# A change to a kernel

A Trainium2 kernel in Tile. Each change is traced through the code before it is run; then its result is given, and at the end why.

## The inputs

From the reference program:

~~~python
kernel_name = 'mk_perceiver_d2_seqx_r2_13f1aa'
~~~

The reference program's inputs, by name, type and shape:

~~~text
x: float32 [16, 64, 512]
ctx_1024: float32 [16, 1601, 512]
mask_Bx1xSxS2_bk1: bool [16, 1, 64, 1601]
L0_xattn_w_sim: float32 [1536]
L0_xattn_b_sim: float32 [1]
L0_xattn_W_qv: float32 [2048, 512]
L0_xattn_b_qv: float32 [512]
L0_attn_Wq: float32 [512, 512]
L0_attn_bq: float32 [512]
L0_attn_Wk: float32 [512, 512]
L0_attn_bk: float32 [512]
L0_attn_Wv: float32 [512, 512]
L0_attn_bv: float32 [512]
L0_attn_Wo: float32 [512, 512]
L0_attn_bo: float32 [512]
L0_ffn_router_w: float32 [512, 8]
L0_ffn_router_b: float32 [8]
L0_ffn_routed_w1: float32 [8, 512, 256]
L0_ffn_routed_w3: float32 [8, 512, 256]
L0_ffn_routed_w2: float32 [8, 256, 512]
L0_ffn_shared_w1: float32 [2, 512, 256]
L0_ffn_shared_w3: float32 [2, 512, 256]
L0_ffn_shared_w2: float32 [2, 256, 512]
L1_xattn_Wq: float32 [512, 512]
L1_xattn_bq: float32 [512]
L1_xattn_Wk: float32 [512, 512]
L1_xattn_bk: float32 [512]
L1_xattn_Wv: float32 [512, 512]
L1_xattn_bv: float32 [512]
L1_xattn_Wo: float32 [512, 512]
L1_xattn_bo: float32 [512]
L1_attn_Wq: float32 [512, 512]
L1_attn_Wk: float32 [512, 512]
L1_attn_Wv: float32 [512, 512]
L1_attn_lq1: float32 [16]
L1_attn_lq2: float32 [16]
L1_attn_lk1: float32 [16]
L1_attn_lk2: float32 [16]
L1_attn_Wo: float32 [512, 512]
L1_attn_bo: float32 [512]
L1_attn_ln1_g: float32 [512]
L1_attn_ln1_b: float32 [512]
L1_attn_ln2_g: float32 [512]
L1_attn_ln2_b: float32 [512]
L1_attn_W1: float32 [2048, 512]
L1_attn_b1: float32 [2048]
L1_attn_W2: float32 [512, 2048]
L1_attn_b2: float32 [512]
L1_ffn_w1: float32 [2048, 512]
L1_ffn_conv_w: float32 [2048, 1, 3]
L1_ffn_conv_b: float32 [2048]
L1_ffn_w2: float32 [512, 2048]
~~~

## The kernel

This version passes the check below. Parts that the changes do not touch are left out, as marked.

~~~python
import math
from contextlib import ExitStack
import concourse.bass as bass
import concourse.tile as tile
from concourse import mybir
from concourse.bass import ds, ts
from concourse.masks import make_identity
from concourse._compat import with_exitstack
F32 = mybir.dt.float32
U8 = mybir.dt.uint8
BF16 = mybir.dt.bfloat16
AF = mybir.ActivationFunctionType
ALU = mybir.AluOpType
AX = mybir.AxisListType
PSUM = bass.MemoryType.PSUM
P = 128
B, S, D, S2 = 16, 64, 512, 1601
NT = B * S // P
NH = 2
TH = NT // NH
NC = D // P
KT = [(k * P, min(P, S2 - k * P)) for k in range((S2 + P - 1) // P)]
KN = [(n * 512, min(512, S2 - n * 512)) for n in range((S2 + 511) // 512)]
NEXP, NSH, FFE = 8, 2, 256
FF = 2048
NF = FF // P
HX, HDX = 16, 32
HA, DA = 16, 16
LAMBDA_INIT = 0.8 - 0.6 * math.exp(-0.3)
# ... lines 30 to 32 left out
_COLS = {}
_n = 0
for _name, _w in (
    ("sim_w1", NC), ("sim_w2", NC), ("sim_w3", NC), ("a0_bq", NC), ("a0_bk", NC),
    ("x1_bq", NC), ("x1_bk", NC), ("x1_bv", NC), ("ln1_g", NC), ("ln1_b", NC),
    ("ln2_g", NC), ("ln2_b", NC), ("b1", NF), ("conv_b", NF), ("conv_w", 3 * NF),
):
    _COLS[_name] = (_n, _w)
    _n += _w
NCOLS = _n
_ROWS = {n: i for i, n in enumerate(("b_qv", "a0_bv", "a0_bo", "x1_bo", "a1_bo", "a1_b2"))}
# ... lines 44 to 51 stand in the diff
    r = pool.tile([P, D], F32, tag="row_" + name, name="row_" + name, bufs=1)
    i = _ROWS[name]
    g.nc.sync.dma_start(out=r, in_=g.rows[i : i + 1, :].to_broadcast([P, D]))
    return r
def col(g, name, i):
    at, n = _COLS[name]
    return g.cols[:, at + i : at + i + 1]
def mm(g, tag="mm"):
    return g.ps.tile([P, 512], F32, tag=tag, name="ps_" + tag, bufs=g.psbufs[tag])
def evac(g, out, in_):
    g.turn ^= 1
    if g.turn:
        g.nc.scalar.copy(out, in_)
    else:
        g.nc.vector.tensor_copy(out, in_)
# ... lines 67 to 74 left out
def ln_stats(g, pool, tiles):
    nc = g.nc
    n = len(tiles)
    mv = pool.tile([P, n, 2], F32, tag=f"ln_mv{n}", name="ln_mv")
    for i, t in enumerate(tiles):
        st = pool.tile([P, 6], F32, tag="ln_st", name="ln_st")
        nc.vector.bn_stats(st, t)
        nc.vector.bn_aggr(mv[:, i, :], st)
    return mv, rstd_of(g, pool, mv[:, :, 1], n)
def ln_apply(g, out, in_, stats, i):
    mv, r = stats
    g.nc.vector.tensor_scalar(
        out, in_, mv[:, i, 0:1], r[:, i : i + 1], ALU.subtract, ALU.mult
    )
def transpose4(g, src):
    pt = mm(g, tag="tp").rearrange("p (c x) -> p c x", c=NC)
    for c in range(NC):
        g.nc.tensor.transpose(pt[:, c, :], src[:, ts(c, P)], g.ident)
    return pt
def norm_half(g, small, upool, tpool, h, keep=False):
    stats = ln_stats(g, small, [g.x[t] for t in range(h * TH, (h + 1) * TH)])
    uT = tpool.tile([P, NC, 512], F32, tag="uT", name="uT")
    us = []
    for i in range(TH):
        u = upool.tile([P, D], F32, tag="u", name="u")
        ln_apply(g, u, g.x[h * TH + i], stats, i)
        evac(g, uT[:, :, ts(i, P)], transpose4(g, u))
        us.append(u)
    return us, uT
def mm_k(g, out, lhs, rhs, n=NC):
    for c in range(n):
        g.nc.tensor.matmul(out, lhsT=lhs(c), rhs=rhs(c), start=(c == 0), stop=(c == n - 1))
def softmax_rows(g, small, p):
    nc = g.nc
    negm = small.tile([P, 1], F32, tag="negm", name="negm")
    nc.vector.tensor_reduce(negm, p, AX.X, ALU.max, negate=True)
    rs = small.tile([P, 1], F32, tag="rs", name="rs")
    nc.scalar.activation(p, p, AF.Exp, bias=negm, accum_out=rs)
    nc.vector.reciprocal(rs, rs)
    return negm, rs
def load_ctx_T(g, pool, b, n):
    k0, w = KN[n]
    tag = "ctxT" if w == 512 else "ctxT_tail"
    t = pool.tile([P, NC, w], F32, tag=tag, name=tag, bufs=None if w == 512 else 2)
    g.nc.sync.dma_start(
        out=t, in_=g.ctx_T[b, :, k0 : k0 + w].rearrange("(c p) k -> p c k", p=P)
    )
    return t
def transpose_keys(g, pool, p):
# ... lines 124 to 131 stand in the diff
            out.append(pT[:kw, j, :])
        kw = min(P, w)
        evac(g, pT[:kw, :blocks, :], pt[:kw, :blocks, :])
    return out
def residual(g, small, t, ps, row):
    tmp = small.tile([P, D], F32, tag="res", name="res")
    g.nc.vector.tensor_tensor(tmp, ps, row, ALU.add)
    g.nc.gpsimd.tensor_tensor(g.x[t], g.x[t], tmp, ALU.add)
def l0_xattn(g, d):
    nc, tc = g.nc, g.tc
    with ExitStack() as es:
        pool = lambda n, k, **kw: es.enter_context(tc.tile_pool(name=n, bufs=k, **kw))
        one = pool("x0_one", 1)
# ... lines 145 to 153 stand in the diff
        bsim = g.misc[:, 8:9]
        wqv = []
        same = one.tile([P, P], F32, tag="same", name="same")
        nc.gpsimd.memset(same, 0.0)
        nc.gpsimd.memset(same[0:S, 0:S], 1.0)
        nc.gpsimd.memset(same[S:P, S:P], 1.0)
# ... lines 160 to 166 stand in the diff
                    encW[:, c, :], encT[:, c, :], col(g, "sim_w3", c), col(g, "sim_w2", c),
                    ALU.mult, ALU.add,
                )
            hqT = tpool.tile([P, NC, 512], F32, tag="hqT", name="hqT", bufs=1)
            mcol = small.tile([P, TH], F32, tag="mcol", name="mcol")
            def similarity(i):
                t = h * TH + i
                p = ppool.tile([P, S2], F32, tag="p", name="p")
                for n, (k0, w) in enumerate(KN):
                    ps = mm(g)
                    cT = [load_ctx_T(g, kpool, 2 * t + j, n) for j in range(2)]
                    for c in range(NC):
                        for j in range(2):
                            nc.tensor.matmul(
                                ps[ts(j, S), :w],
                                lhsT=encW[:, c, ds(i * P + j * S, S)], rhs=cT[j][:, c, :],
# ... lines 183 to 191 left out
                negm, rs = softmax_rows(g, small, p)
# ... lines 193 to 196 left out
            def attended(i, p, rs):
                t = h * TH + i
                pT = transpose_keys(g, ptpool, p)
                po = mm(g, tag="acc")
                for n, (k0, w) in enumerate(KN):
                    kb = (w + P - 1) // P
                    kw = min(P, w)
# ... lines 204 to 252 left out
            for i in range(TH):
                t = h * TH + i
                eT, qT = encT[:, :, ts(i, P)], hqT[:, :, ts(i, P)]
# ... lines 256 to 265 left out
                nc.vector.tensor_tensor(f3, eT, pc, ALU.mult)
                po = mm(g, tag="acc")
                feats = (eT, qT, f2, f3)
                mm_k(
                    g, po,
                    lambda k: feats[k // NC][:, k % NC, :],
                    lambda k: wqv[k // NC][:, k % NC, :],
                    n=4 * NC,
                )
                residual(g, spool, t, po, brow)
def l0_attn(g, d):
    nc, tc = g.nc, g.tc
    with ExitStack() as es:
        pool = lambda n, k, **kw: es.enter_context(tc.tile_pool(name=n, bufs=k, **kw))
        one = pool("a0_one", 1)
        small = pool("a0_small", 4)
        upool = pool("a0_u", 3)
# ... lines 283 to 289 stand in the diff
        nc.gpsimd.affine_select(
            out=causal, in_=causal, compare_op=ALU.is_ge, fill=-1e30, base=0,
            pattern=[[-1, P]], channel_multiplier=1,
        )
        nc.gpsimd.memset(causal[S:P, 0:S], -1e30)
        for h in range(NH):
            _, uT = norm_half(g, small, upool, tpool, h)
            qT = tpool.tile([P, NC, 512], F32, tag="qT", name="qT")
            kT = tpool.tile([P, NC, 512], F32, tag="kT", name="kT")
            for f in range(NC):
                ps = mm(g)
                mm_k(g, ps, lambda c: wq[:, c, ts(f, P)], lambda c: uT[:, c, :])
                nc.vector.tensor_scalar(
                    qT[:, f, :], ps, col(g, "a0_bq", f), float(D) ** -0.5, ALU.add, ALU.mult
                )
                ps = mm(g)
                mm_k(g, ps, lambda c: wk[:, c, ts(f, P)], lambda c: uT[:, c, :])
                nc.scalar.activation(kT[:, f, :], ps, AF.Identity, bias=col(g, "a0_bk", f))
            vs = []
# ... lines 309 to 314 left out
            ps_, os_ = [], []
            for i in range(TH):
# ... lines 317 to 324 left out
                ps_.append((p, softmax_rows(g, small, p)[1]))
            for i, (p, rs) in enumerate(ps_):
                pt = mm(g, tag="tp")
                nc.tensor.transpose(pt[:, :P], p, g.ident)
                pT = spool.tile([P, P], F32, tag="pT", name="pT")
                nc.scalar.copy(pT, pt[:, :P])
                po = mm(g, tag="acc")
                nc.tensor.matmul(po, lhsT=pT, rhs=vs[i], start=True, stop=True)
                o = spool.tile([P, D], F32, tag="o", name="o", bufs=TH)
                nc.scalar.activation(o, po, AF.Copy, scale=rs)
                os_.append(o)
            for i, o in enumerate(os_):
                oT = spool.tile([P, NC, P], F32, tag="oT", name="oT")
                evac(g, oT, transpose4(g, o))
                py = mm(g, tag="acc")
                mm_k(g, py, lambda c: oT[:, c, :], lambda c: wo[:, c, :])
# ... lines 341 to 346 stand in the diff
        small = pool("f0_small", 2)
        upool = pool("f0_u", 3)
        tpool = pool("f0_t", 2)
        w2pool = pool("f0_w2", 4)
        spool = pool("f0_s", 3)
        rw = one.tile([P, NC, NEXP], F32, tag="rw", name="rw")
        nc.sync.dma_start(out=rw, in_=d["router_w"])
        before = one.tile([P, NEXP, NEXP], F32, tag="before", name="before")
        nc.gpsimd.memset(before, 0.0)
        for e in range(1, NEXP):
# ... lines 357 to 359 left out
        for h in range(NH):
            _, uT = norm_half(g, small, upool, tpool, h)
            uTs.append(uT)
            ps = mm(g, tag="tp")
            pl = ps[:, : TH * NEXP].rearrange("p (t e) -> p t e", t=TH)
# ... lines 365 to 392 left out
        for e in range(NEXP + NSH):
# ... lines 394 to 398 left out
            w2 = w2pool.tile([P, FFE // P, D], F32, tag="w2", name="w2")
            nc.sync.dma_start(out=w2, in_=d["e_w2"][e].rearrange("(c p) n -> p c n", p=P))
            for h in range(NH):
                hT = spool.tile([P, FFE // P, 512], F32, tag="hT", name="hT")
                for f in range(FFE // P):
                    ps1 = mm(g)
                    mm_k(g, ps1, lambda c: w13[:, 0, c, ts(f, P)], lambda c: uTs[h][:, c, :])
                    ps3 = mm(g)
                    mm_k(g, ps3, lambda c: w13[:, 1, c, ts(f, P)], lambda c: uTs[h][:, c, :])
                    si = spool.tile([P, 512], F32, tag="si", name="si")
                    nc.scalar.activation(si, ps1, AF.Silu)
                    nc.vector.tensor_tensor(hT[:, f, :], si, ps3, ALU.mult)
                for i in range(TH):
                    t = h * TH + i
                    po = mm(g, tag="acc")
                    mm_k(
                        g, po, lambda c: hT[:, c, ts(i, P)], lambda c: w2[:, c, :],
                        n=FFE // P,
                    )
                    if e < NEXP:
                        nc.vector.scalar_tensor_tensor(
                            g.x[t], po, gates[h][:, i, e : e + 1], g.x[t], ALU.mult, ALU.add
# ... lines 421 to 520 stand in the diff
        def finish(b, po, rs8):
            t, hb = divmod(b, 2)
            pt = mm(g, tag="tp")
            nc.tensor.transpose(pt[:NP, :P], rs8, g.ident)
            rsT = small.tile([NP, P], F32, tag="rsT", name="rsT")
            nc.vector.tensor_copy(rsT, pt[:NP, :P])
            pr = mm(g, tag="tp")
            for f in range(NC):
                for j in range(2):
                    nc.tensor.matmul(
# ... lines 531 to 540 stand in the diff
                rows = ts(r, HDX)
                nc.vector.tensor_tensor(
                    oT[rows, :, ts(hb, S)], pv[rows, :, r % 2, :], rb[rows], ALU.mult
# ... lines 544 to 673 stand in the diff
                att, att, m.unsqueeze(2).to_broadcast([P, 32, 32]), ALU.subtract
            )
            nc.scalar.activation(att, att, AF.Exp)
# ... lines 677 to 692 stand in the diff
            nc.vector.tensor_scalar(big, big, 1.0, None, ALU.max)
# ... lines 694 to 700 stand in the diff
            nc.vector.scalar_tensor_tensor(inv, inv, EPS, inv, ALU.mult, ALU.mult)
            nc.vector.scalar_tensor_tensor(r, r, 1.0 / 32, inv, ALU.mult, ALU.add)
            nc.vector.tensor_scalar(r, r, 1e-6, None, ALU.max)
            nc.scalar.activation(r, r, AF.Sqrt)
            nc.vector.reciprocal(r, r)
            nc.vector.scalar_tensor_tensor(
                big, big, 2.0**-64 * math.sqrt(32.0), r, ALU.mult, ALU.is_lt
# ... lines 708 to 764 stand in the diff
        pool = lambda n, k, **kw: es.enter_context(tc.tile_pool(name=n, bufs=k, **kw))
        one = pool("f1_one", 1)
        small = pool("f1_small", 4)
        upool = pool("f1_u", 3)
# ... lines 769 to 776 stand in the diff
            for k, w in enumerate(ws):
                nc.vector.tensor_reduce(
                    part[:, k : k + 1], w, AX.XY, ALU.add, apply_absolute_value=True
                )
            ps = mm(g, tag="tp")
            nc.tensor.matmul(ps[:, :4], lhsT=g.ones, rhs=part, start=True, stop=True)
            inv = one.tile([P, 1], F32, tag="inv" + name, name="inv")
            nc.vector.tensor_reduce(inv, ps[:, :4], AX.X, ALU.add)
            nc.vector.tensor_scalar(inv, inv, 1.0 / (D * FF), EPS, ALU.mult, ALU.max)
            sc = one.tile([P, 1], F32, tag="sc" + name, name="sc")
            nc.vector.reciprocal(sc, inv)
            out = []
            for k, w in enumerate(ws):
                wb = one.tile([P, NC, 512], BF16, tag=f"b{name}{k}", name="wb")
                nc.vector.tensor_scalar(w, w, sc, 1.0, ALU.mult, ALU.min)
                nc.vector.tensor_scalar(w, w, -1.0, MAGIC, ALU.max, ALU.add)
# ... lines 793 to 812 left out
        w1, inv1 = ternary("w1T")
        w2, inv2 = ternary("w2T")
        for h in range(NH):
            stats = ln_stats(g, small, [g.x[h * TH + i] for i in range(TH)])
            uT = tpool.tile([P, NC, 512], BF16, tag="uT", name="uT")
            amax = small.tile([P, TH], F32, tag="amax1", name="amax1")
            us = []
# ... lines 820 to 841 left out
            for f in range(NF):
# ... lines 843 to 848 left out
                hs = spool.tile([P, nb, S], F32, tag="hs", name="hs")
# ... lines 850 to 876 left out
            qT = hpool.tile([P, NF, 512], BF16, tag="qT", name="qT")
            for f in range(NF):
                nc.gpsimd.tensor_tensor(sT[:, f, :], sT[:, f, :], scb, ALU.mult)
                nc.vector.tensor_scalar(qT[:, f, :], sT[:, f, :], MAGIC, MAGIC, ALU.add, ALU.subtract)
            for i in range(TH):
                t = h * TH + i
                po = mm(g, tag="acc")
                mm_k(
                    g, po, lambda f: qT[:, f, ts(i, P)],
                    lambda f: w2[f // 4][:, f % 4, :], n=NF,
                )
                o = spool.tile([P, D], F32, tag="out", name="o")
                nc.vector.scalar_tensor_tensor(
                    o, po, inv[:, i : i + 1], g.x[t], ALU.mult, ALU.add
                )
                nc.sync.dma_start(out=out[ts(t, P), :], in_=o)
def start(ctx, tc, d):
    nc = tc.nc
    g = Ctx()
# ... lines 896 to 902 stand in the diff
    for t in range(NT):
        xt = const.tile([P, D], F32, tag=f"x{t}", name="xt")
        nc.sync.dma_start(out=xt, in_=d["x"][ts(t, P), :])
        g.x.append(xt)
    g.ident = const.tile([P, P], F32, tag="ident", name="ident")
    make_identity(nc, g.ident)
    g.ones = const.tile([P, P], F32, tag="ones", name="ones")
    nc.gpsimd.memset(g.ones, 1.0)
    g.cols = const.tile([P, NCOLS], F32, tag="cols", name="cols")
    nc.sync.dma_start(out=g.cols, in_=d["cols"])
    g.misc = const.tile([P, NMISC], F32, tag="misc", name="misc")
    nc.sync.dma_start(out=g.misc, in_=d["misc"].to_broadcast([P, NMISC]))
    return g
@with_exitstack
def perceiver_kernel(ctx: ExitStack, tc: tile.TileContext, d: dict, out: bass.AP):
    g = start(ctx, tc, d)
# ... lines 919 to 926 stand in the diff
    def columns(v):
        return np.asarray(v).reshape(-1, P).T
    a = {}
    a["x"] = np.asarray(i["x"]).reshape(B * S, D)
    a["ctx"] = np.asarray(i["ctx_1024"])
    a["ctx_T"] = a["ctx"].transpose(0, 2, 1)
    a["mask"] = np.asarray(i["mask_Bx1xSxS2_bk1"]).reshape(B, S, S2)
    w_sim = np.asarray(i["L0_xattn_w_sim"])
    conv_w = np.asarray(i["L1_ffn_conv_w"]).reshape(NF, P, 3).transpose(1, 0, 2)
    parts = {
        "sim_w1": columns(w_sim[:D]), "sim_w2": columns(w_sim[D : 2 * D]),
        "sim_w3": columns(w_sim[2 * D :]),
        "a0_bq": columns(i["L0_attn_bq"]), "a0_bk": columns(i["L0_attn_bk"]),
        "x1_bq": columns(i["L1_xattn_bq"]), "x1_bk": columns(i["L1_xattn_bk"]),
        "x1_bv": columns(i["L1_xattn_bv"]),
        "ln1_g": columns(i["L1_attn_ln1_g"]), "ln1_b": columns(i["L1_attn_ln1_b"]),
# ... lines 943 to 993 left out
~~~

## The check

Each version is built for the chip and then run in the instruction-level simulator with its race detector on. The run must end, and the outputs must be finite and agree with the reference within bounds. A version can fail by a data race, a semaphore race, a deadlock, NaN or inf, wrong values, a read of memory that it has not written, or a refusal by the build. The simulator fills memory that was never written with NaN and refuses most reads of bytes that still belong to an earlier tile. Tile gives a tile its slot at its first write; tiles of one tag take their slots in the order in which the code first writes them, while other ready work may be reordered; a deadlock over slots is found when the kernel is built. The race detector takes semaphore waits and drains, with what follows from them, as order. Queue order serves between TensorE's matmuls and transposes, except in the row-tile case below; on another engine it does not order a compute instruction's write after an earlier compute instruction's read, whatever the distance. It also counts as data races, when nothing orders them, two engines on one PSUM bank and 32-partition quadrant, reads included; two matmuls from different row tiles of one tiling mode into one bank and quadrant; and two Pool instructions in which different Q7 cores both read or both write the same 16 partitions, the cores being counted from each operand's start partition. A wait on an engine's compute instruction covers its earlier compute instructions. Most reads of SBUF or PSUM bytes last written under another tensor's name are refused, padding included.

## Change 1, to the kernel above

~~~diff
--- before.py
+++ after.py
@@ -44,8 +44,8 @@
 NMISC = 8 + 1 + 4 * DA
 class Ctx:
     pass
-def load_unit(g, src):
-    w = g.wpool.tile([P, NC, 512], F32, tag="w", name="w")
+def load_unit(g, src, pool=None):
+    w = (pool or g.wpool).tile([P, NC, 512], F32, tag="w", name="w")
     g.nc.sync.dma_start(out=w, in_=src.rearrange("(c p) n -> p c n", p=P))
     return w
 def load_row(g, pool, name):
@@ -124,8 +124,9 @@
     out = []
     for n, (k0, w) in enumerate(KN):
         pt = mm(g, tag="tp").rearrange("p (c x) -> p c x", c=4)
-        pT = pool.tile([P, 4, P], F32, tag="pT", name="pT")
         blocks = (w + P - 1) // P
+        tag = "pT" if blocks > 1 else "pT_tail"
+        pT = pool.tile([P, blocks, P], F32, tag=tag, name="pT", bufs=None if blocks > 1 else 2)
         for j in range(blocks):
             kw = min(P, w - j * P)
             g.nc.tensor.transpose(pt[:kw, j, :], p[:, k0 + j * P : k0 + j * P + kw], g.ident)
@@ -145,9 +146,9 @@
         small = pool("x0_small", 4)
         upool = pool("x0_u", TH + 2)
         tpool = pool("x0_t", 2)
-        kpool = pool("x0_k", 7)
+        kpool = pool("x0_k", 6)
         ppool = pool("x0_p", 2)
-        ptpool = pool("x0_pt", 5)
+        ptpool = pool("x0_pt", 4)
         fpool = pool("x0_f", 2)
         spool = pool("x0_s", 1)
         brow = load_row(g, one, "b_qv")
@@ -160,7 +161,7 @@
         for h in range(NH):
             enc, encT = norm_half(g, small, upool, tpool, h)
             if not wqv:
-                wqv = [load_unit(g, d["W_qv"][ts(k, 512), :]) for k in range(4)]
+                wqv = [load_unit(g, d["W_qv"][ts(k, 512), :], own) for k, own in enumerate((None,) * 3 + (one,))]
             encW = one.tile([P, NC, 512], F32, tag="encW", name="encW")
             for c in range(NC):
                 nc.vector.tensor_scalar(
@@ -283,7 +284,8 @@
         tpool = pool("a0_t", 2)
         vpool = pool("a0_v", TH + 2)
         spool = pool("a0_s", 3)
-        wq, wk, wv, wo = (load_unit(g, d["a0_W" + n]) for n in "qkvo")
+        wq, wk, wv = (load_unit(g, d["a0_W" + n]) for n in "qkv")
+        wo = load_unit(g, d["a0_Wo"], one)
         bv, bo = load_row(g, one, "a0_bv"), load_row(g, one, "a0_bo")
         causal = one.tile([P, P], F32, tag="causal", name="causal")
         nc.gpsimd.memset(causal, 0.0)
@@ -341,6 +343,8 @@
                 residual(g, spool, h * TH + i, py, bo)
 def l0_ffn(g, d):
     nc, tc = g.nc, g.tc
+    for w, n in ((g.wk, "k"), (g.wv, "v")):
+        nc.sync.dma_start(out=w, in_=d["x1_W" + n].rearrange("(c p) n -> p c n", p=P))
     with ExitStack() as es:
         pool = lambda n, k, **kw: es.enter_context(tc.tile_pool(name=n, bufs=k, **kw))
         one = pool("f0_one", 1)
@@ -421,100 +425,126 @@
                         )
                     else:
                         nc.vector.tensor_tensor(g.x[t], po, g.x[t], ALU.add)
-def l1_xattn(g, d):
+KC = [(0, 384), (384, 384), (768, 384), (1152, 449)]
+def l1_layer(g, d):
     nc, tc = g.nc, g.tc
-    wq, wk, wv, wo = (load_unit(g, d["x1_W" + n]) for n in "qkvo")
+    wk, wv = g.wk, g.wv
+    NP = HX // 2
     with ExitStack() as es:
         pool = lambda n, k, **kw: es.enter_context(tc.tile_pool(name=n, bufs=k, **kw))
-        one = pool("x1_one", 1)
-        small = pool("x1_small", 4)
-        bo = load_row(g, one, "x1_bo")
+        one = pool("l1_one", 1)
+        small = pool("l1_small", 2)
+        cpool = pool("x1_c", 3)
+        kpool = pool("x1_k", 6)
+        vpool = pool("x1_v", 16)
+        mpool = pool("x1_m", 1)
+        ppool = pool("x1_p", 4)
+        ptpool = pool("x1_pt", 6)
+        spool = pool("x1_s", 1)
+        apool = pool("a1_s", 1)
+        prod = pool("a1_prod", 2)
+        x1bo = load_row(g, one, "x1_bo")
+        a1bo, b2 = load_row(g, one, "a1_bo"), load_row(g, one, "a1_b2")
         parity = one.tile([P, 2], F32, tag="parity", name="parity")
         nc.gpsimd.memset(parity, 0.0)
         for r in range(4):
             nc.gpsimd.memset(parity[ts(r, HDX), r % 2 : r % 2 + 1], float(HDX) ** -0.5)
-        qTs = []
-        with tc.tile_pool(name="x1_u", bufs=2) as upool, tc.tile_pool(name="x1_t", bufs=1) as tpool:
-            for h in range(NH):
-                _, uT = norm_half(g, small, upool, tpool, h)
-                qT = one.tile([P, NC, 512], F32, tag=f"qT{h}", name="qT")
-                for f in range(NC):
-                    ps = mm(g)
-                    mm_k(g, ps, lambda c: wq[:, c, ts(f, P)], lambda c: uT[:, c, :])
-                    nc.scalar.activation(qT[:, f, :], ps, AF.Identity, bias=col(g, "x1_bq", f))
-                qTs.append(qT)
-        cpool = pool("x1_c", 3)
-        kpool = pool("x1_k", 4)
-        vpool = pool("x1_v", 13)
-        mpool = pool("x1_m", 2)
-        ppool = pool("x1_p", 4)
-        ptpool = pool("x1_pt", 8)
-        spool = pool("x1_s", 2)
-        ctxs, kTs = {}, {}
+        spread = one.tile([NP, 2, NC, P], F32, tag="spread", name="spread")
+        nc.gpsimd.memset(spread, 0.0)
+        for j in range(2):
+            for pl in range(2):
+                nc.gpsimd.memset(spread[:, j, :, ds((2 * pl + j) * HDX, HDX)], 1.0)
+            nc.gpsimd.affine_select(
+                out=spread[:, j], in_=spread[:, j], compare_op=ALU.is_equal, fill=0.0,
+                base=0, pattern=[[-2, NC], [-1, 2], [0, 2 * HDX]], channel_multiplier=1,
+            )
+        lam = one.tile([P, 2], F32, tag="lam", name="lam")
+        lq = g.misc[:, 9 : 9 + 4 * DA].rearrange("p (k q d) -> p k q d", k=2, q=2)
+        lprod = one.tile([P, 2, DA], F32, tag="lprod", name="lprod")
+        nc.vector.tensor_tensor(lprod, lq[:, :, 0, :], lq[:, :, 1, :], ALU.mult)
+        nc.vector.tensor_reduce(lam, lprod, AX.X, ALU.add)
+        nc.scalar.activation(lam, lam, AF.Exp)
+        nc.vector.scalar_tensor_tensor(
+            lam[:, 0:1], lam[:, 0:1], LAMBDA_INIT, lam[:, 1:2], ALU.add, ALU.subtract
+        )
+        zero = one.tile([P, 1], F32, tag="zero", name="zero")
+        nc.gpsimd.memset(zero, 0.0)
+        ctxs, kTs, vs = {}, {}, {}
         def load_ctx(b):
-            ctxs[b] = [load_ctx_T(g, cpool, b, n) for n in range(len(KN))]
+            for n, (k0, w) in enumerate(KC):
+                tag = "ctxT" if n < 3 else "ctxT_last"
+                t = cpool.tile([P, NC, w], F32, tag=tag, name=tag, bufs=None if n < 3 else 1)
+                nc.sync.dma_start(
+                    out=t, in_=g.ctx_T[b, :, k0 : k0 + w].rearrange("(c p) k -> p c k", p=P)
+                )
+                ctxs[b, n] = t
         def project_k(b, f, n):
-            if (b, f) not in kTs:
-                kTs[b, f] = kpool.tile([P, S2], F32, tag="kT", name="kT")
-            k0, w = KN[n]
+            w = KC[n][1]
             ps = mm(g)
-            mm_k(g, ps[:, :w], lambda c: wk[:, c, ts(f, P)], lambda c: ctxs[b][n][:, c, :])
-            nc.scalar.activation(
-                kTs[b, f][:, k0 : k0 + w], ps[:, :w], AF.Identity, bias=col(g, "x1_bk", f)
-            )
-        def project_v(b):
-            vs = []
-            for k, (k0, kw) in enumerate(KT):
+            mm_k(g, ps[:, :w], lambda c: wk[:, c, ts(f, P)], lambda c: ctxs[b, n][:, c, :])
+            tag = "kT" if n < 3 else "kT_last"
+            kT = kpool.tile([P, w], F32, tag=tag, name=tag, bufs=None if n < 3 else 2)
+            nc.scalar.activation(kT, ps[:, :w], AF.Identity, bias=col(g, "x1_bk", f))
+            kTs[b, f, n] = kT
+        def project_v(b, half, n):
+            k0, w = KC[n]
+            for k in range((w + P - 1) // P):
+                kw = min(P, w - k * P)
                 ps = mm(g)
                 mm_k(
-                    g, ps[:kw, :],
-                    lambda c: ctxs[b][k // 4][:, c, ds((k % 4) * P, kw)],
-                    lambda c: wv[:, c, :],
-                )
-                v = vpool.tile([P, D], F32, tag="v", name="v")
-                evac(g, v[:kw], ps[:kw, :])
-                vs.append(v)
-            return vs
-        def prepare(b):
+                    g, ps[:kw, :256],
+                    lambda c: ctxs[b, n][:, c, ds(k * P, kw)],
+                    lambda c: wv[:, c, ts(half, 256)],
+                )
+                v = vpool.tile([P, 256], F32, tag="v", name="v")
+                evac(g, v[:kw], ps[:kw, :256])
+                vs[b, half, k0 // P + k] = v[:kw]
+        def queries(t):
+            u = apool.tile([P, D], F32, tag="z", name="u")
+            ln_apply(g, u, g.x[t], ln_stats(g, small, [g.x[t]]), 0)
+            uT = apool.tile([P, NC, P], F32, tag="hT", name="uT", bufs=2)
+            evac(g, uT, transpose4(g, u))
+            wq = load_unit(g, d["x1_Wq"])
+            ps = mm(g).rearrange("p (f x) -> p f x", f=NC)
+            for f in range(NC):
+                mm_k(g, ps[:, f, :], lambda c: wq[:, c, ts(f, P)], lambda c: uT[:, c, :])
+            qT = spool.tile([P, NC, P], F32, tag="qT", name="qT", bufs=2)
+            at, n = _COLS["x1_bq"]
+            nc.vector.tensor_tensor(
+                qT, ps, g.cols[:, at : at + n].unsqueeze(2).to_broadcast([P, NC, P]), ALU.add
+            )
+            return qT
+        def prepare(b, qT):
             mk = mpool.tile([P, S2], U8, tag="mk", name="mk")
             for j in range(2):
                 nc.sync.dma_start(out=mk[ts(j, S), :], in_=g.mask[b])
             nc.vector.tensor_scalar(mk, mk, 0.0, None, ALU.is_equal)
-            qbd = spool.tile([P, NC, 2, S], F32, tag="qbd", name="qbd")
-            h, i = divmod(b, B // NH)
+            qbd = spool.tile([P, NC, 2, S], F32, tag="qbd", name="qbd", bufs=2)
             for j in range(2):
                 nc.vector.tensor_scalar(
-                    qbd[:, :, j, :], qTs[h][:, :, ts(i, S)], parity[:, j : j + 1], None, ALU.mult
+                    qbd[:, :, j, :], qT[:, :, ts(b % 2, S)], parity[:, j : j + 1], None, ALU.mult
                 )
             return mk, qbd
-        def scores(b, f, mk, qbd, between):
-            ps_ = []
-            for j in range(2):
-                p = ppool.tile([P, S2], F32, tag="p", name="p")
-                nc.gpsimd.memset(p, -1e15)
-                ps_.append(p)
-            for n, (k0, w) in enumerate(KN):
-                banks = [mm(g), mm(g)]
-                for j in range(2):
-                    nc.tensor.matmul(
-                        banks[j][:, :w],
-                        lhsT=qbd[ts(j, 2 * HDX), f].rearrange("p j s -> p (j s)"),
-                        rhs=kTs[b, f][ts(j, 2 * HDX), k0 : k0 + w],
-                        start=True, stop=True,
-                    )
-                for j in range(2):
-                    nc.vector.copy_predicated(
-                        ps_[j][:, k0 : k0 + w], mk[:, k0 : k0 + w], banks[j][:, :w]
-                    )
-                between(n)
-            return ps_
-        def attend(b, f, ps_, vs, po, rs8):
-            pTs = [transpose_keys(g, ptpool, p) for p in ps_]
-            for k, (k0, kw) in enumerate(KT):
+        def scores(b, f, ns, ps_, mk, qbd):
+            banks = [(n, j, mm(g)) for n in ns for j in range(2)]
+            for n, j, bank in banks:
+                nc.tensor.matmul(
+                    bank[:, : KC[n][1]],
+                    lhsT=qbd[ts(j, 2 * HDX), f].rearrange("p j s -> p (j s)"),
+                    rhs=kTs[b, f, n][ts(j, 2 * HDX), :],
+                    start=True, stop=True,
+                )
+            for n, j, bank in banks:
+                k0, w = KC[n]
+                nc.vector.copy_predicated(
+                    ps_[j][:, k0 : k0 + w], mk[:, k0 : k0 + w], bank[:, :w]
+                )
+        def attend(b, f, pTs, po):
+            for k in range(len(KT)):
                 for j in range(2):
                     nc.tensor.matmul(
                         po[ts(j, 2 * HDX), ts(f, P)],
-                        lhsT=vs[k][:kw, ts(2 * f + j, 2 * HDX)], rhs=pTs[j][k],
+                        lhsT=vs[b, f // 2, k][:, ts(2 * (f % 2) + j, 2 * HDX)], rhs=pTs[j][k],
                         start=(k == 0), stop=(k == len(KT) - 1),
                     )
         otile = {}
@@ -531,10 +561,10 @@
                         pr[:, ts(f, S)], lhsT=spread[:, j, f, :], rhs=rsT[:, ts(j, S)],
                         start=(j == 0), stop=(j == 1),
                     )
-            rb = spool.tile([P, NC, S], F32, tag="rb", name="rb", bufs=1)
+            rb = spool.tile([P, NC, S], F32, tag="rb", name="rb")
             nc.scalar.copy(rb.rearrange("p f s -> p (f s)"), pr[:, : NC * S])
             if hb == 0:
-                otile[t] = spool.tile([P, NC, P], F32, tag="oT", name="oT", bufs=1)
+                otile[t] = spool.tile([P, NC, P], F32, tag="oT", name="oT")
             oT = otile[t]
             pv = po.rearrange("p (f j s) -> p f j s", f=NC, j=2)
             for r in range(4):
@@ -544,130 +574,60 @@
                 )
             if hb == 0:
                 return
+            wo = load_unit(g, d["x1_Wo"])
             at, n = _COLS["x1_bv"]
             nc.vector.tensor_tensor(
                 oT, oT, g.cols[:, at : at + n].unsqueeze(2).to_broadcast([P, NC, P]), ALU.add
             )
             py = mm(g, tag="acc")
             mm_k(g, py, lambda c: oT[:, c, :], lambda c: wo[:, c, :])
-            residual(g, spool, t, py, bo)
+            residual(g, spool, t, py, x1bo)
             otile.pop(t)
-        NP = HX // 2
-        spread = one.tile([NP, 2, NC, P], F32, tag="spread", name="spread")
-        nc.gpsimd.memset(spread, 0.0)
-        for j in range(2):
-            for pl in range(2):
-                nc.gpsimd.memset(spread[:, j, :, ds((2 * pl + j) * HDX, HDX)], 1.0)
-            nc.gpsimd.affine_select(
-                out=spread[:, j], in_=spread[:, j], compare_op=ALU.is_equal, fill=0.0,
-                base=0, pattern=[[-2, NC], [-1, 2], [0, 2 * HDX]], channel_multiplier=1,
-            )
-        AHEAD = 3
-        load_ctx(0)
-        for f in range(AHEAD):
-            for n in range(len(KN)):
-                project_k(0, f, n)
-        pending = None
-        vs = None
-        for b in range(B):
-            mk, qbd = prepare(b)
-            po = rs8 = None
-            for f in range(NC):
-                bk, fk = divmod(b * NC + f + AHEAD, NC)
-                ps_ = scores(
-                    b, f, mk, qbd, lambda n: project_k(bk, fk, n) if bk < B else None
-                )
-                if pending is not None:
-                    attend(*pending)
-                if f == 0:
-                    if pending is not None:
-                        finish(b - 1, *pending[-2:])
-                    vs = project_v(b)
-                    po = mm(g, tag="acc")
-                    rs8 = small.tile([P, NP], F32, tag="rs8", name="rs8")
-                    if b + 1 < B:
-                        load_ctx(b + 1)
-                for j, p in enumerate(ps_):
-                    rs = softmax_rows(g, small, p)[1]
-                    nc.vector.tensor_copy(rs8[:, 2 * f + j : 2 * f + j + 1], rs)
-                pending = (b, f, ps_, vs, po, rs8)
-        attend(*pending)
-        finish(B - 1, *pending[-2:])
-def l1_attn(g, d):
-    nc, tc = g.nc, g.tc
-    QT = 2
-    wq, wk, wv, wo = (load_unit(g, d["a1_W" + n]) for n in "qkvo")
-    with ExitStack() as es:
-        pool = lambda n, k, **kw: es.enter_context(tc.tile_pool(name=n, bufs=k, **kw))
-        one = pool("a1_one", 1)
-        small = pool("a1_small", 4)
-        upool = pool("a1_u", 4)
-        spool = pool("a1_s", 2)
-        qpool = pool("a1_q", 2)
-        prod = pool("a1_prod", 4)
-        hpool = pool("a1_h", 1)
-        w1, w2 = [], []
-        for k in range(4):
-            w = one.tile([P, NC, 512], F32, tag=f"w1_{k}", name="w1")
-            nc.sync.dma_start(out=w, in_=d["W1T"][:, ts(k, 512)].rearrange("(c p) n -> p c n", p=P))
-            w1.append(w)
-        for k in range(4):
-            w = one.tile([P, NC, 512], F32, tag=f"w2_{k}", name="w2")
-            nc.sync.dma_start(out=w, in_=d["W2T"][ts(k, 512), :].rearrange("(c p) n -> p c n", p=P))
-            w2.append(w)
-        bo, b2 = load_row(g, one, "a1_bo"), load_row(g, one, "a1_b2")
-        lam = one.tile([P, 2], F32, tag="lam", name="lam")
-        lq = g.misc[:, 9 : 9 + 4 * DA].rearrange("p (k q d) -> p k q d", k=2, q=2)
-        lprod = one.tile([P, 2, DA], F32, tag="lprod", name="lprod")
-        nc.vector.tensor_tensor(lprod, lq[:, :, 0, :], lq[:, :, 1, :], ALU.mult)
-        nc.vector.tensor_reduce(lam, lprod, AX.X, ALU.add)
-        nc.scalar.activation(lam, lam, AF.Exp)
-        nc.vector.scalar_tensor_tensor(
-            lam[:, 0:1], lam[:, 0:1], LAMBDA_INIT, lam[:, 1:2], ALU.add, ALU.subtract
-        )
         CH = 2
-        def products(q, k, out, split):
+        def products(q, k, out, n, split):
             kv = k.rearrange("p (j d) -> p j d", d=16).unsqueeze(1).to_broadcast([P, CH, 32, 16])
-            n = q.shape[1] // 16 // CH
-            for i in range(n):
+            for i in range(n // CH):
                 pr = prod.tile([P, CH, 32, 16], F32, tag="prod", name="prod")
-                qv = q[:, ts(i, CH * 16)].rearrange("p (i d) -> p i d", d=16)
+                qv = q[:, ts(i, CH), :]
                 eng = nc.gpsimd if i % split == split - 1 else nc.vector
                 eng.tensor_tensor(pr, qv.unsqueeze(2).to_broadcast([P, CH, 32, 16]), kv, ALU.mult)
                 nc.vector.tensor_reduce(
                     out[:, ts(i, CH * 32)], pr.rearrange("p i j d -> p (i j) d"), AX.X, ALU.add
                 )
-        def norm_T(src, stats, i, gname, bname, dst):
-            z = spool.tile([P, D], F32, tag="z", name="z")
-            ln_apply(g, z, src, stats, i)
+                if i % 4 == 3:
+                    yield
+        def norm_T(src, gname, bname):
+            z = apool.tile([P, D], F32, tag="z", name="z")
+            ln_apply(g, z, src, ln_stats(g, small, [src]), 0)
             pt = transpose4(g, z)
+            dst = apool.tile([P, NC, P], F32, tag="hT", name="hT", bufs=2)
             for c in range(NC):
                 nc.scalar.activation(
                     dst[:, c, :], pt[:, c, :], AF.Identity,
                     scale=col(g, gname, c), bias=col(g, bname, c),
                 )
-        def project(t):
-            u = upool.tile([P, D], F32, tag="u", name="u")
+            return dst
+        def later(t):
+            u = apool.tile([P, D], F32, tag="u", name="u")
             ln_apply(g, u, g.x[t], ln_stats(g, small, [g.x[t]]), 0)
-            hT = spool.tile([P, NC, P], F32, tag="hT", name="hT")
-            norm_T(u, ln_stats(g, small, [u]), 0, "ln1_g", "ln1_b", hT)
+            hT = norm_T(u, "ln1_g", "ln1_b")
             qkv = []
-            for w, s in ((wq, float(DA) ** -0.5), (wk, 1.0), (wv, 1.0)):
+            for n, s in (("q", float(DA) ** -0.5), ("k", 1.0), ("v", 1.0)):
+                w = load_unit(g, d["a1_W" + n])
                 ps = mm(g)
                 mm_k(g, ps, lambda c: hT[:, c, :], lambda c: w[:, c, :])
-                o = qpool.tile([P, D], F32, tag=f"qkv{len(qkv)}", name="qkv")
+                o = apool.tile([P, D], F32, tag="qkv" + n, name="qkv")
                 nc.scalar.activation(o, ps, AF.Copy, scale=s)
                 qkv.append(o)
-            return u, qkv
-        def attention(q, k, v):
-            raw = spool.tile([P, 32 * 32], F32, tag="raw", name="raw", bufs=1)
-            products(q, k, raw, 3)
-            isnum = spool.tile([P, 32 * 32], U8, tag="isnum", name="isnum", bufs=1)
-            nc.vector.tensor_tensor(isnum, raw, raw, ALU.is_equal)
+            q, k, v = qkv
+            yield
+            att = apool.tile([P, 32, 32], F32, tag="att", name="att")
+            raw = att.rearrange("p i j -> p (i j)")
+            yield from products(q.rearrange("p (i d) -> p i d", d=16), k, raw, 32, 3)
+            nan = apool.tile([P, 32 * 32], U8, tag="nan", name="nan")
+            nc.vector.tensor_tensor(nan, raw, raw, ALU.not_equal)
             nc.vector.tensor_scalar(raw, raw, FMAX, -FMAX, ALU.min, ALU.max)
-            att = spool.tile([P, 32, 32], F32, tag="att", name="att", bufs=1)
-            nc.gpsimd.memset(att, 0.0)
-            nc.vector.copy_predicated(att.rearrange("p i j -> p (i j)"), isnum, raw)
+            nc.vector.copy_predicated(raw, nan, zero.to_broadcast([P, 32 * 32]))
             m = small.tile([P, 32], F32, tag="am", name="am")
             nc.vector.tensor_reduce(m, att, AX.X, ALU.max)
             nc.vector.tensor_tensor(
@@ -677,16 +637,17 @@
             nc.vector.tensor_reduce(m, att, AX.X, ALU.add)
             nc.vector.reciprocal(m, m)
             nc.vector.tensor_scalar(m[:, HA:], m[:, HA:], lam[:, 0:1], None, ALU.mult)
-            a2 = spool.tile([P, 2, HA, HA], F32, tag="a2", name="a2", bufs=1)
             for c in range(2):
                 hs = slice(c * HA, (c + 1) * HA)
                 nc.gpsimd.tensor_tensor(
-                    a2[:, c], att[:, hs, hs], m[:, hs].unsqueeze(2).to_broadcast([P, HA, HA]),
-                    ALU.mult,
-                )
-            nc.vector.tensor_tensor(a2[:, 0], a2[:, 0], a2[:, 1], ALU.subtract)
-            o = spool.tile([P, D], F32, tag="o", name="o")
-            products(a2[:, 0].rearrange("p a h -> p (a h)"), v, o, 2)
+                    att[:, hs, hs], att[:, hs, hs],
+                    m[:, hs].unsqueeze(2).to_broadcast([P, HA, HA]), ALU.mult,
+                )
+            a2 = att[:, :HA, :HA]
+            nc.vector.tensor_tensor(a2, a2, att[:, HA:, HA:], ALU.subtract)
+            yield
+            o = apool.tile([P, D], F32, tag="qkvq", name="o")
+            yield from products(a2, v, o, HA, 2)
             o3 = o.rearrange("p (a d) -> p a d", a=HA)
             big = small.tile([P, HA], F32, tag="big", name="big")
             nc.vector.tensor_reduce(big, o3, AX.X, ALU.max, apply_absolute_value=True)
@@ -694,7 +655,7 @@
             inv = small.tile([P, HA], F32, tag="inv", name="inv")
             nc.vector.reciprocal(inv, big)
             nc.vector.tensor_tensor(o3, o3, inv.unsqueeze(2).to_broadcast([P, HA, 32]), ALU.mult)
-            sq = spool.tile([P, D], F32, tag="z", name="sq")
+            sq = apool.tile([P, D], F32, tag="z", name="sq")
             nc.scalar.activation(sq, o, AF.Square)
             r = small.tile([P, HA], F32, tag="rms", name="rms")
             nc.vector.tensor_reduce(r, sq.rearrange("p (a d) -> p a d", a=HA), AX.X, ALU.add)
@@ -708,57 +669,90 @@
             )
             nc.vector.scalar_tensor_tensor(r, r, 1.0 - LAMBDA_INIT, big, ALU.mult, ALU.mult)
             nc.vector.tensor_tensor(o3, o3, r.unsqueeze(2).to_broadcast([P, HA, 32]), ALU.mult)
-            return o
-        def connect(u, o):
-            oT = spool.tile([P, NC, P], F32, tag="hT", name="oT")
+            oT = apool.tile([P, NC, P], F32, tag="hT", name="oT", bufs=2)
             evac(g, oT, transpose4(g, o))
-            py = mm(g, tag="acc")
+            wo = load_unit(g, d["a1_Wo"])
+            py = mm(g)
             mm_k(g, py, lambda c: oT[:, c, :], lambda c: wo[:, c, :])
-            nc.vector.tensor_tensor(o, py, bo, ALU.add)
+            nc.vector.tensor_tensor(o, py, a1bo, ALU.add)
             nc.gpsimd.tensor_tensor(u, u, o, ALU.add)
-        def feed_forward(tiles, us):
-            stats = ln_stats(g, small, us)
-            h2T = hpool.tile([P, NC, QT * P], F32, tag="h2T", name="h2T")
-            for i in range(QT):
-                norm_T(us[i], stats, i, "ln2_g", "ln2_b", h2T[:, :, ts(i, P)])
-            hid = hpool.tile([P, NF, QT * P], F32, tag="hid", name="hid")
-            for f in range(NF):
-                ps = mm(g)
-                mm_k(
-                    g, ps[:, : QT * P],
-                    lambda c: w1[f // 4][:, c, ts(f % 4, P)],
-                    lambda c: h2T[:, c, :],
-                )
-                nc.scalar.activation(hid[:, f, :], ps[:, : QT * P], AF.Relu, bias=col(g, "b1", f))
-            sums = []
-            for i, t in enumerate(tiles):
-                nc.gpsimd.tensor_tensor(us[i], us[i], b2, ALU.add)
-                nc.gpsimd.tensor_tensor(g.x[t], g.x[t], us[i], ALU.add)
-                po = mm(g, tag="acc")
-                mm_k(
-                    g, po, lambda f: hid[:, f, ts(i, P)],
-                    lambda f: w2[f // 4][:, f % 4, :], n=NF,
-                )
-                sums.append((g.x[t], po))
-            return sums
-        def add(sums):
-            for x, po in sums:
-                nc.vector.tensor_tensor(x, po, x, ALU.add)
-        sums, us = [], []
-        ahead = project(0)
-        for t in range(NT):
-            u, qkv = ahead
-            if t + 1 < NT:
-                ahead = project(t + 1)
-            o = attention(*qkv)
-            add(sums)
-            sums = []
-            connect(u, o)
-            us.append(u)
-            if len(us) == QT:
-                sums = feed_forward(range(t + 1 - QT, t + 1), us)
-                us = []
-        add(sums)
+            yield
+            h2T = norm_T(u, "ln2_g", "ln2_b")
+            nc.gpsimd.tensor_tensor(u, u, b2, ALU.add)
+            nc.gpsimd.tensor_tensor(g.x[t], g.x[t], u, ALU.add)
+            po = mm(g, tag="acc")
+            for k in range(4):
+                w = load_unit(g, d["W1T"][:, ts(k, 512)])
+                ps = mm(g).rearrange("p (f x) -> p f x", f=4)
+                hid = apool.tile([P, 4, P], F32, tag="hid", name="hid", bufs=2)
+                for f in range(4):
+                    mm_k(g, ps[:, f, :], lambda c: w[:, c, ts(f, P)], lambda c: h2T[:, c, :])
+                    nc.scalar.activation(
+                        hid[:, f, :], ps[:, f, :], AF.Relu, bias=col(g, "b1", 4 * k + f)
+                    )
+                w = load_unit(g, d["W2T"][ts(k, 512), :])
+                for f in range(4):
+                    nc.tensor.matmul(
+                        po, lhsT=hid[:, f, :], rhs=w[:, f, :],
+                        start=(k + f == 0), stop=(k + f == 6),
+                    )
+                if k == 1:
+                    yield
+            nc.vector.tensor_tensor(g.x[t], po, g.x[t], ALU.add)
+        load_ctx(0)
+        qT = queries(0)
+        for n in range(len(KC)):
+            project_k(0, 0, n)
+        pending = None
+        behind = iter(())
+        for b in range(B):
+            if b % 2 == 0 and b > 0:
+                qT = qT_next
+            mk, qbd = prepare(b, qT)
+            for f in range(NC):
+                bk, fk = divmod(b * NC + f + 1, NC)
+                ahead = (lambda n: project_k(bk, fk, n)) if bk < B else (lambda n: None)
+                ps_ = []
+                for j in range(2):
+                    p = ppool.tile([P, S2], F32, tag="p", name="p")
+                    nc.gpsimd.memset(p, -1e15)
+                    ps_.append(p)
+                scores(b, f, (0, 1), ps_, mk, qbd)
+                pTs = []
+                if pending is not None:
+                    pTs.append(transpose_keys(g, ptpool, pending[2][0]))
+                scores(b, f, (2, 3), ps_, mk, qbd)
+                rs = [softmax_rows(g, small, p)[1] for p in ps_]
+                if pending is not None:
+                    pTs.append(transpose_keys(g, ptpool, pending[2][1]))
+                    attend(*pending[:2], pTs, pending[3])
+                    if f == 0:
+                        finish(b - 1, *pending[3:])
+                if f == 0:
+                    po = mm(g, tag="acc")
+                    rs8 = small.tile([P, NP], F32, tag="rs8", name="rs8")
+                for j in range(2):
+                    nc.vector.tensor_copy(rs8[:, 2 * f + j : 2 * f + j + 1], rs[j])
+                for n in range(len(KC)):
+                    ahead(n)
+                    if f % 2 == 0:
+                        project_v(b, f // 2, n)
+                if f == 2 and b + 1 < B:
+                    load_ctx(b + 1)
+                if b % 2 == 1 and f == 1 and b + 1 < B:
+                    qT_next = queries(b // 2 + 1)
+                pending = (b, f, ps_, po, rs8)
+                if b % 2 == 0 and b > 0 and f == 0:
+                    behind = later(b // 2 - 1)
+                for _ in range(2):
+                    next(behind, None)
+            for _ in behind if b % 2 == 1 else ():
+                pass
+        pTs = [transpose_keys(g, ptpool, p) for p in pending[2]]
+        attend(*pending[:2], pTs, pending[3])
+        finish(B - 1, *pending[3:])
+        for _ in later(NT - 1):
+            pass
 def l1_ffn(g, d, out):
     nc, tc = g.nc, g.tc
     with ExitStack() as es:
@@ -769,8 +763,10 @@
         tpool = pool("f1_t", 2)
         spool = pool("f1_s", 3)
         hpool = pool("f1_h", 1)
+        wpool = pool("f1_w", 1)
         def load(name, k):
-            return load_unit(g, d[name][:, ts(k, 512)] if name == "w1T" else d[name][ts(k, 512), :])
+            src = d[name][:, ts(k, 512)] if name == "w1T" else d[name][ts(k, 512), :]
+            return load_unit(g, src, None if k < 3 else wpool)
         def ternary(name):
             ws = [load(name, k) for k in range(4)]
             part = small.tile([P, 4], F32, tag="wpart", name="wpart")
@@ -896,7 +892,8 @@
     g.nc, g.tc, g.turn = nc, tc, 0
     g.ctx, g.ctx_T, g.mask, g.rows = d["ctx"], d["ctx_T"], d["mask"], d["rows"]
     const = ctx.enter_context(tc.tile_pool(name="const", bufs=1))
-    g.wpool = ctx.enter_context(tc.tile_pool(name="weights", bufs=4))
+    g.wpool = ctx.enter_context(tc.tile_pool(name="weights", bufs=3))
+    g.wk, g.wv = (const.tile([P, NC, 512], F32, tag="x1w" + n, name="x1w") for n in "kv")
     g.ps = ctx.enter_context(tc.tile_pool(name="psum", bufs=2, space=PSUM))
     g.psbufs = {"mm": 4, "tp": 2, "acc": 2}
     g.x = []
@@ -919,8 +916,7 @@
     l0_xattn(g, d)
     l0_attn(g, d)
     l0_ffn(g, d)
-    l1_xattn(g, d)
-    l1_attn(g, d)
+    l1_layer(g, d)
     l1_ffn(g, d, out)
 def layout(i):
     import numpy as np
~~~

### Trace

**Step 1. Hunks.**
- `load_unit` takes an optional pool; the tag stays "w".
- `transpose_keys` sizes pT as `[P, blocks, P]`, with tag "pT_tail" (2 slots) for one block.
- `l0_xattn`: kpool 7→6, ptpool 5→4, fourth `wqv` unit in `one`.
- `l0_attn`: `wo` in `one`.
- `l0_ffn`: DMAs into `g.wk` and `g.wv`.
- `l1_xattn` and `l1_attn` merge into `l1_layer`: chunks KC, half-width v, queries per tile, generator `later`, NaN replacement in place.
- `l1_ffn`: fourth unit in pool "f1_w".
- `start`: wpool 4→3, two 8 KiB const tiles. The entry calls `l1_layer`.

**Step 2. Weight slots.** Do three "w" slots suffice? `l0_xattn` holds three in wpool and one in `one`. `l0_attn` holds q, k, v in wpool. `ternary` holds k=0..2 in wpool and k=3 in f1_w; the next call waits for their release. In `l1_layer` every unit is consumed before another must stay live, and no unit crosses a `yield`: the one at `if k == 1` comes after the last use of `w`. `g.wk` and `g.wv` are written by the `x1_W` DMAs under their own names before any `project_k`.

**Step 3. transpose_keys.** KN is 512, 512, 512, 65. Blocks are 4, 4, 4, 1, giving 13 entries, the last `pT[:65, 0, :]`. The evacuation writes `[:65, :1]`, exactly what is read. In `l1_layer` two calls live together need 6 pT and 2 tails, equal to the buffers. `attend` frees them within the trip.

**Step 4. Chunk indices.** KC starts 0, 384, 768, 1152 give k0//P = 0, 3, 6, 9. The last width 449 gives blocks 9..12, with 449-384 = 65 rows. So `vs[b, half, 0..12]` exists and row counts match pTs. Columns `ts(2*(f%2)+j, 64)` stay inside 256: f=3, j=1 gives 192..255 of half 1. PSUM widths 384 and 449 fit a bank.

**Step 5. v, kT and ctx lifetimes.** v has 16 slots, 13 per half. Half 0 serves attend(b,0) at f=1 and attend(b,1) at f=2; the latter precedes `project_v(b, 1, n)` in that trip. Half 1 is last read at b+1, f=0, again before `project_v`. kT has 6+2 slots for two sets. ctx: at f=2 `ahead` projects (b,3) and `project_v` runs half 1, then `load_ctx(b+1)`; f=3 projects (b+1,0) from the new context. No old context is needed after its reload.

**Step 6. Generator counts and "acc".** Yields in `later`: 1, then 16 products with 4, then 1, then 8 products with 2, then 1 after connect, then 1 at k=1: ten. Two `next` per f: at b=2 eight are used; at b=3, f=0 calls 9 and 10 run, so `later`'s po is first written there; f=1 finishes it.

Can acc (2 slots) lock? At b=3, f=0, `finish(2)` has already read po(2), and hb=0 returns before py. Then later-po takes one slot, and po(3) takes the other at f=1. Later-po ends at f=1. At b=4, f=0 `finish(3)` uses po(3) and py, and po(4) is first written at f=1. At the end, po(15) and py use two, then later(7) one. In-order execution always has a slot.

**Step 7. Other single-slot tags across yields.** h2T ("hT", 2 slots) is live at call 10 while `queries(b // 2 + 1)` runs at f=1: its uT takes the second slot and is consumed immediately. "z" is never live over a yield. "qkvq" is reused for `o` only after q's last read in the first products. "u", "att", "qkvk", "qkvv" belong to one generator, drained by `for _ in behind` on odd b. p has 4 slots for two pending and two new. oT spans even to odd finish only. rs has two slots for its two values, copied to rs8 in the same trip.

**Step 8. PSUM flags.** In `queries` and the FFN, four groups share one bank, each with start at c=0. The Trainium skill's PSUM page says `first_mm` clears bits over the bank and keeps data; groups run one after another, so finished columns stand. Po's FFN chain starts only at k=f=0 and stops at k=f=3 (sum 6). ScalarE reads `ps[:, f, :]` between groups of the same bank, and Tile serialises same-bank pairs of engines. In `scores` the two row tiles write separate banks; four banks equal mm's four slots. `attend`'s two j write different quadrants.

**Step 9. Arithmetic.** raw: 16 × 64 = 1024 columns; o: 8 × 64 = 512. `a2` is the view `att[:, :HA, :HA]`, sliced [P,2,16] as the former flat form was. `nan` is taken before the clamp, and NaN places become `zero`; that matches zero-fill with predicated numbers. `zero` is memset in the prologue. The b2 addition follows `norm_T(u, ...)`, as before. x[t] reaches `later(t)` at b=2t+2 after `finish(2t+1)`. `queries(t)` reads x[t] before its residual. `b % 2` selects the right query columns.

**Step 10. Operands.** `qT` takes one PSUM input and an SBUF broadcast on VectorE: legal. GpSimd touches only SBUF: att in place, same partitions and so the same cores. `copy_predicated` with a step-0 source on VectorE is new; no printed rule refuses it.

**Step 11. Space in `l1_layer`, bytes per partition, padding to 32.** const 34624; weights 24576; one 10464; small about 2048 (`rstd_of` is left out, taken as one column); ctx 25632; k 12864; v 16384; mask 1632; p 25728; pT 13312; spool 13312; apool 23552; prod 8192. total 212320 against about 212,800, so about 500 remain. The former `l1_xattn` on the same count is about 212096, so it sat at nearly the same edge and passed. The fit is tight but holds on the printed lines.

Elsewhere: `l0_xattn` grows about 7 KiB to roughly 200000 plus left-out tiles; `l1_ffn` grows 16 KiB. Neither total can be formed in full.

**Step 12. Weighing.** No deadlock, unwritten read or wrong index follows from the printed lines. The riskiest new access is later-po sharing acc with po(b); it closes on hb=0 at odd b, where `finish` takes no py. The remaining risk is the build's space check. A pass is expected.

Verdict before the run: it passes the check (chance of passing: 82 in 100).

### Result

The version passed the check.

## Why change 1 passed

A near version deadlocked:

~~~text
DeadlockException: Deadlock detected!
Tile q_19382 (needed by I-19383, InstTensorScalarPtr from kernel.py::824) is waiting for a slot of tag 'q' (without tag= or offset=, a tile's tag is its name) of pool 'f1_u' (bufs=3); all of that tag's slots are held by q_19355, q_19364, q_19373.
Tile w_19250 (needed by I-19251, InstDMACopy from kernel.py::49) is waiting for a slot of tag 'w' (without tag= or offset=, a tile's tag is its name) of pool 'weights' (bufs=3); all of that tag's slots are held by w_19244, w_19246, w_19248.
If the tiles on a line above must be live at the same time, raise bufs= for their tag or give some of them another tag.
[cut]
~~~

From that version to this one:

~~~diff
--- before.py
+++ after.py
@@ -125,6 +125,7 @@
     for n, (k0, w) in enumerate(KN):
         pt = mm(g, tag="tp").rearrange("p (c x) -> p c x", c=4)
-        pT = pool.tile([P, 4, P], F32, tag="pT", name="pT")
         blocks = (w + P - 1) // P
+        tag = "pT" if blocks > 1 else "pT_tail"
+        pT = pool.tile([P, blocks, P], F32, tag=tag, name="pT", bufs=None if blocks > 1 else 2)
         for j in range(blocks):
             kw = min(P, w - j * P)
@@ -148,5 +149,5 @@
         kpool = pool("x0_k", 6)
         ppool = pool("x0_p", 2)
-        ptpool = pool("x0_pt", 5)
+        ptpool = pool("x0_pt", 4)
         fpool = pool("x0_f", 2)
         spool = pool("x0_s", 1)
@@ -439,5 +440,5 @@
         mpool = pool("x1_m", 1)
         ppool = pool("x1_p", 4)
-        ptpool = pool("x1_pt", 5)
+        ptpool = pool("x1_pt", 6)
         spool = pool("x1_s", 1)
         apool = pool("a1_s", 1)
@@ -763,6 +764,8 @@
         spool = pool("f1_s", 3)
         hpool = pool("f1_h", 1)
+        wpool = pool("f1_w", 1)
         def load(name, k):
-            return load_unit(g, d[name][:, ts(k, 512)] if name == "w1T" else d[name][ts(k, 512), :])
+            src = d[name][:, ts(k, 512)] if name == "w1T" else d[name][ts(k, 512), :]
+            return load_unit(g, src, None if k < 3 else wpool)
         def ternary(name):
             ws = [load(name, k) for k in range(4)]
~~~

The easiest place to break is `ternary`, because `bufs=3` now stands for pool "weights". `ws = [load(name, k) for k in range(4)]` loads four units tagged "w". Each is reduced into `part`, but the rewriting `nc.vector.tensor_scalar(w, w, sc, 1.0, ALU.mult, ALU.min)` needs `sc`, which needs all four reductions. So the first three units cannot be released before the fourth is loaded.

In the near version `load` took all four from the three-slot pool. Its message says so: `w_19250` waits for tag 'w' of 'weights' while `w_19244`, `w_19246` and `w_19248` hold every slot. The 'q' line in 'f1_u' is likely a consequence; the message does not say which wait came first.

Here `return load_unit(g, src, None if k < 3 else wpool)` puts unit k=3 in "f1_w", so all four live at once. `bufs=4` protected the earlier kernel. The rule comes from the message and code: tiles that must be live together need as many slots. The other differing lines concern pT, a tag the message does not list.

The trace in hindsight. The forecast was right. Step 2 decided it: "`ternary` holds k=0..2 in wpool and k=3 in f1_w", exactly the line that separates the two versions, though it did not spell out that `sc` needs all four units. Step 12 ranked the shared acc slots as riskiest, a different place. Recounted: ten yields; 6 pT and 2 tails; 212320 bytes against about 212,800. The pass settles the space doubts of step 11, in which `rstd_of` and parts of two layers were left out, and step 10's `copy_predicated` with a step-0 source as far as the build and simulator go; that operand on a chip is not run. Step 2 also rests on left-out lines at the end of `ternary`.

To carry over. When a change cuts the slots of a shared weight pool, find in every user the tiles that must be live together, such as units all reduced before any is rewritten, and count them against the slots.
